# A change to a kernel

A Trainium2 kernel in Tile for eight cores. Each change is traced through the code before it is run; then its result is given, and at the end why.

## The inputs

From the reference program:

~~~python
kernel_name = 'mk_pixart_seq_d1_seqx_r2_87c654'
~~~

The reference program's inputs, by name, type and shape, before any split over the cores:

~~~text
x: bfloat16 [16, 224, 512]
cond_1024: bfloat16 [16, 512]
ctx_1024: bfloat16 [16, 750, 512]
L0_xcond_W_mod: bfloat16 [512, 3072]
L0_xcond_b_mod: bfloat16 [3072]
L0_xcond_W_qkv: bfloat16 [512, 1536]
L0_xcond_b_qkv: bfloat16 [1536]
L0_xcond_W_proj: bfloat16 [512, 512]
L0_xcond_b_proj: bfloat16 [512]
L0_xcond_W_qc: bfloat16 [512, 512]
L0_xcond_b_qc: bfloat16 [512]
L0_xcond_W_kvc: bfloat16 [512, 1024]
L0_xcond_b_kvc: bfloat16 [1024]
L0_xcond_W_cproj: bfloat16 [512, 512]
L0_xcond_b_cproj: bfloat16 [512]
L0_xcond_W_mlp1: bfloat16 [512, 2048]
L0_xcond_b_mlp1: bfloat16 [2048]
L0_xcond_W_mlp2: bfloat16 [2048, 512]
L0_xcond_b_mlp2: bfloat16 [512]
~~~

## The kernel

This version passes the check below. Lines that stand in the diff are not repeated here, as marked.

~~~python
import concourse.bass as bass
import concourse.tile as tile
from concourse import mybir
from concourse.masks import make_identity
from concourse.replica_groups import get_cc_xor_peer_info
BF = mybir.dt.bfloat16
F32 = mybir.dt.float32
AF = mybir.ActivationFunctionType
OP = mybir.AluOpType
PRE = "L0_xcond_"
R8 = ("core_a", "core_b", "hbm")
GROUPS = [list(range(8))]
N = 224
S = 750
KT = 125
HD = 32
SC = HD ** -0.5
def input_shard_spec():
    return {
        "x": (R8, None, None),
        "ctx_1024": (R8, None, None),
        PRE + "W_mod": (None, R8),
        PRE + "b_mod": (R8,),
    }
def kernel(tc, ins, outs):
    nc = tc.nc
    out = outs[0]
# ... lines 28 to 85 stand in the diff
            return rs, nm
        def stats(src, mv, i, np_):
# ... lines 88 to 351 stand in the diff
                    n = 0
                    for s in range(1, 8):
                        p = get_cc_xor_peer_info(arm.logical + s, s, node_id_4=arm.node_id_4)
                        n += bin(p.peer_dma_mask).count("1")
                    for i in range(4):
# ... lines 357 to 362 stand in the diff
~~~

## The check

Each version is built for the chip and then run in the instruction-level simulator with its race detector on. The run must end, and the outputs must be finite and agree with the reference within bounds. A version can fail by a data race, a semaphore race, a deadlock, NaN or inf, wrong values, a read of memory that it has not written, or a refusal by the build. The simulator fills memory that was never written with NaN and refuses most reads of bytes that still belong to an earlier tile. Tile gives a tile its slot at its first write; tiles of one tag take their slots in the order in which the code first writes them, while other ready work may be reordered; a deadlock over slots is found when the kernel is built.

## Change 1, to the kernel above

~~~diff
--- before.py
+++ after.py
@@ -28,58 +28,98 @@
     w = {k[len(PRE):]: v for k, v in ins.items() if k.startswith(PRE)}
     x_in, c_in, ctx_in = ins["x"], ins["cond_1024"], ins["ctx_1024"]
     V, A, G, T = nc.vector, nc.scalar, nc.gpsimd, nc.tensor
+    ET = mybir.EngineType
     with tc.tile_pool(name="per", bufs=1) as P, \
             tc.tile_pool(name="ov", bufs=1) as OV, \
             tc.tile_pool(name="wk", bufs=2) as K, \
-            tc.tile_pool(name="pt", bufs=3) as PTP, \
+            tc.tile_pool(name="pt", bufs=1) as PTP, \
             tc.psum_pool(name="psS", bufs=2) as psS, \
             tc.psum_pool(name="psO", bufs=1) as psO, \
             tc.psum_pool(name="psD", bufs=3) as psD:
+        gated = []
+        def load(dst, src, gate=True):
+            i = nc.sync.dma_start(out=dst, in_=src)
+            if gate:
+                gated.append(i)
         c16 = OV.tile([16, 512], BF, name="c16", offset=49152)
-        nc.sync.dma_start(out=c16[:], in_=c_in[:, :])
+        load(c16[:], c_in[:, :], False)
         Wmod = OV.tile([128, 4, 384], BF, name="Wmod", offset=49152 + 1024)
-        nc.sync.dma_start(out=Wmod[:], in_=w["W_mod"][:, :].rearrange("(kc p) n -> p kc n", p=128))
+        load(Wmod[:], w["W_mod"][:, :].rearrange("(kc p) n -> p kc n", p=128), False)
         rows = P.tile([35, 128], BF, name="rows")
         r128 = lambda ap: ap.rearrange("(r p) -> r p", p=128)
+        A.dma_start(out=rows[32:35, :], in_=r128(w["b_mod"][:]))
         A.dma_start(out=rows[0:4, :], in_=r128(w["b_qkv"][0:512]))
         A.dma_start(out=rows[4:8, :], in_=r128(w["b_qkv"][1024:1536]))
         A.dma_start(out=rows[8:12, :], in_=r128(w["b_qc"][:]))
         A.dma_start(out=rows[12:16, :], in_=r128(w["b_kvc"][512:1024]))
         A.dma_start(out=rows[16:32, :], in_=r128(w["b_mlp1"][:]))
-        A.dma_start(out=rows[32:35, :], in_=r128(w["b_mod"][:]))
-        x_sb = P.tile([128, 2, 2, 512], BF, name="x_sb")
-        nc.sync.dma_start(out=x_sb[:, :, 0, :], in_=x_in[:, 0:128, :].rearrange("b p d -> p b d"))
-        nc.sync.dma_start(out=x_sb[:, :, 1, :], in_=x_in[:, 96:224, :].rearrange("b p d -> p b d"))
-        ctx_sb = [OV.tile([KT, 6, 512], BF, name=f"ctx{b}", offset=6144 * b) for b in range(2)]
-        load_ctx = lambda b: nc.sync.dma_start(out=ctx_sb[b][:], in_=ctx_in[b, :, :].rearrange("(p t) d -> p t d", t=6))
-        load_ctx(0)
-        def wload(name, kin, nout, offset=None):
-            eng = nc.sync
+        ctx_sb = [[OV.tile([KT, 3, 512], BF, name=f"ctx{b}{h}", offset=6144 * b + 3072 * h) for h in range(2)] for b in range(2)]
+        def load_ctx(b, h, gate):
+            load(ctx_sb[b][h][:], ctx_in[b, :, :].rearrange("(p t) d -> p t d", t=6)[:, 3 * h:3 * h + 3, :], gate)
+        x_sb = [P.tile([128, 2, 512], BF, name=f"x_sb{b}") for b in range(2)]
+        def load_x(b, gate):
+            load(x_sb[b][:, 0, :], x_in[b, 0:128, :], gate)
+            load(x_sb[b][:, 1, :], x_in[b, 96:224, :], gate)
+        def wload(name, c0, c1, offset=None, gate=True):
+            kin = w[name].shape[0] // 128
             if offset is None:
-                t = P.tile([128, kin // 128, nout], BF, name="w_" + name)
+                t = P.tile([128, kin, c1 - c0], BF, name=f"w_{name}{c0}")
             else:
-                t = OV.tile([128, kin // 128, nout], BF, name="w_" + name, offset=offset)
-            eng.dma_start(out=t[:], in_=w[name][:, :].rearrange("(kc p) n -> p kc n", p=128))
+                t = OV.tile([128, kin, c1 - c0], BF, name=f"w_{name}{c0}", offset=offset)
+            load(t[:], w[name][:, c0:c1].rearrange("(kc p) n -> p kc n", p=128), gate)
             return t
-        Wqkv = wload("W_qkv", 512, 1536, 32768)
-        Wkvc = wload("W_kvc", 512, 1024, 24576)
-        load_ctx(1)
-        Wproj = wload("W_proj", 512, 512)
-        Wqc = wload("W_qc", 512, 512)
-        Wcproj = wload("W_cproj", 512, 512)
+        load_ctx(0, 0, False)
+        load_ctx(0, 1, False)
+        Wkc = wload("W_kvc", 0, 512, 24576, False)
+        load_x(0, False)
+        Wqk = wload("W_qkv", 0, 1024, 32768)
+        Wv = wload("W_qkv", 1024, 1536, 32768 + 8192)
+        Wvc = wload("W_kvc", 512, 1024, 24576 + 4096)
+        load_x(1, True)
+        Wproj = wload("W_proj", 0, 512)
         brow = P.tile([128, 3, 512], BF, name="brow")
         for i, n in enumerate(("b_proj", "b_cproj", "b_mlp2")):
-            nc.sync.dma_start(out=brow[:, i, :], in_=w[n][:].partition_broadcast(128))
-        Wm1 = wload("W_mlp1", 512, 2048)
-        Wm2 = wload("W_mlp2", 2048, 512)
+            load(brow[:, i, :], w[n][:].partition_broadcast(128))
+        Wqc = wload("W_qc", 0, 512)
+        load_ctx(1, 0, True)
+        load_ctx(1, 1, True)
+        Wcproj = wload("W_cproj", 0, 512)
+        Wm1 = wload("W_mlp1", 0, 2048)
+        Wm2 = wload("W_mlp2", 0, 512)
         ident = P.tile([128, 128], BF, name="ident")
         make_identity(nc, ident[:])
-        mhalf = P.tile([128, 12], F32, name="mhalf")
+        mhalf = P.tile([128, 4], F32, name="mhalf")
         V.memset(mhalf[:], -0.5)
+        ones = P.tile([128, 1], BF, name="ones")
+        V.memset(ones[:], 1.0)
+        rdall = P.tile([128, 16, 8], F32, name="rdall")
+        tasks, avail = [], {}
+        def add(name, cost, needs, fn, lat=900):
+            tasks.append((name, cost, needs, fn, lat))
+        clk = {"pe": 0, "act": 0}
+        def run_tasks():
+            todo = list(tasks)
+            tasks.clear()
+            while todo:
+                best = None
+                for i, (name, cost, needs, fn, lat) in enumerate(todo):
+                    if any(n not in avail for n in needs):
+                        continue
+                    t = max([avail[n] for n in needs], default=0)
+                    if best is None or t < best[0]:
+                        best = (t, i)
+                    if t <= clk["pe"]:
+                        best = (t, i)
+                        break
+                assert best is not None, [x[0] for x in todo][:5]
+                name, cost, needs, fn, lat = todo.pop(best[1])
+                clk["pe"] = max(clk["pe"], best[0]) + cost
+                fn()
+                avail.setdefault(name, clk["pe"] + lat)
         def rstd_nmr(mv, n, np_):
-            ve = K.tile([128, n], F32, name="ve", tag=f"ve{n}")
-            rs = K.tile([128, n], F32, name="rs", tag=f"rs{n}", bufs=4)
-            nm = K.tile([128, n], F32, name="nm", tag=f"nm{n}", bufs=4)
+            ve = K.tile([128, n], F32, name="ve", tag=f"ve{n}", bufs=4)
+            rs = K.tile([128, n], F32, name="rs", tag=f"rs{n}", bufs=6)
+            nm = K.tile([128, n], F32, name="nm", tag=f"nm{n}", bufs=6)
             V.tensor_scalar(out=ve[:np_], in0=mv[:np_, :, 1], scalar1=1e-6, scalar2=None, op0=OP.add)
             G.tensor_tensor(out=rs[:np_], in0=ve[:np_], in1=mhalf[:np_, :n], op=OP.pow)
             V.scalar_tensor_tensor(out=nm[:np_], in0=mv[:np_, :, 0], scalar=-1.0, in1=rs[:np_], op0=OP.mult, op1=OP.mult)
@@ -88,264 +128,366 @@
             st = K.tile([128, 6], F32, name="st", tag="st", bufs=4)
             V.bn_stats(st[:np_], src)
             V.bn_aggr(mv[:np_, i, :], st[:np_])
-        th = OV.tile([16, 512], F32, name="th", offset=49152 + 4096)
-        A.activation(th[:], c16[:], AF.Tanh, scale=0.5)
-        V.tensor_scalar(out=th[:], in0=th[:], scalar1=0.5, scalar2=0.5, op0=OP.mult, op1=OP.add)
-        sc16 = OV.tile([16, 512], BF, name="sc16", offset=49152 + 6144)
-        V.tensor_tensor(out=sc16[:], in0=th[:], in1=c16[:], op=OP.mult)
-        pt = psD.tile([128, 4, 16], BF, name="pst", tag="d")
-        for kc in range(4):
-            T.transpose(pt[:, kc, :], sc16[:, kc * 128:(kc + 1) * 128], ident[:16, :16])
-        sT = P.tile([128, 4, 16], BF, name="sT")
-        V.tensor_copy(sT[:], pt[:])
-        pv = psD.tile([128, 36], BF, name="psv", tag="d")
-        T.transpose(pv[:, 0:35], rows[:], ident[:35, :35])
+        def ln_tile(src):
+            mv = K.tile([128, 1, 2], F32, name="mv", tag="mv1", bufs=4)
+            stats(src, mv, 0, 128)
+            rs, nm = rstd_nmr(mv, 1, 128)
+            xn = K.tile([128, 512], BF, name="xn", tag="xn", bufs=4)
+            V.tensor_scalar(out=xn[:], in0=src, scalar1=rs[:, 0:1], scalar2=nm[:, 0:1], op0=OP.mult, op1=OP.add)
+            return xn
+        LO = (0, 96)
+        WD = (96, 128)
+        def transp_tile(xn, t):
+            pT = psD.tile([128, 4, 128], BF, name="pT", tag="d")
+            for kc in range(4):
+                T.transpose(pT[:, kc, 0:WD[t]], xn[:, kc * 128:(kc + 1) * 128], ident[:, 0:WD[t]])
+            return pT
+        st_ = {}
+        def mod_a():
+            pt = psD.tile([128, 4, 16], BF, name="pst", tag="d")
+            for kc in range(4):
+                T.transpose(pt[:, kc, :], c16[:, kc * 128:(kc + 1) * 128], ident[:16, :16])
+            th = K.tile([128, 4, 16], F32, name="th", tag="th", bufs=1)
+            A.activation(th[:], pt[:], AF.Tanh, scale=0.5)
+            sT = P.tile([128, 4, 16], BF, name="sT")
+            V.scalar_tensor_tensor(out=sT[:], in0=th[:], scalar=1.0, in1=pt[:], op0=OP.add, op1=OP.mult)
+            st_["sT"] = sT
         vecT = P.tile([128, 35], F32, name="vecT")
-        V.tensor_copy(vecT[:], pv[:, 0:35])
         bq, bv, bqc, bvc, bm1, bmod = (vecT[:, a:b] for a, b in ((0, 4), (4, 8), (8, 12), (12, 16), (16, 32), (32, 35)))
         mod_src = P.tile([128, 8, 3, 2], F32, name="mod_src")
-        pm = psD.tile([128, 3, 16], F32, name="psm", tag="d")
-        for m in range(3):
-            for kc in range(4):
-                T.matmul(pm[:, m, :], lhsT=Wmod[:, kc, m * 128:(m + 1) * 128], rhs=sT[:, kc, :], start=kc == 0, stop=kc == 3)
-        for m in range(3):
-            V.tensor_scalar(out=mod_src[:, :, m, :], in0=pm[:, m, :].rearrange("p (d b) -> p d b", b=2),
-                            scalar1=bmod[:, m:m + 1], scalar2=None, op0=OP.add)
         modT = P.tile([128, 8, 6], F32, name="modT")
-        with tc.collective(replica_groups=GROUPS, shared_outs=[modT[:]], sems=1) as cc:
-            inc = cc.remote_dma_broadcast_einops(modT[:], mod_src[:].rearrange("p d m b -> p d (m b)"),
-                                                 remote_sem=cc.sems[0], rearrange="R P S F -> S P R F")
-            cc.wait_inc(cc.sems[0], inc, acquire=[modT[:]])
-        mod = modT[:].rearrange("p r (m b) -> p (r m) b", b=2)
         modS = P.tile([128, 24, 2], F32, name="modS")
-        V.tensor_copy(modS[:], mod)
         sc1 = P.tile([128, 2, 4, 2], F32, name="sc1")
-        V.tensor_scalar(out=sc1[:, 0], in0=modS[:, 4:8, :], scalar1=1.0, scalar2=None, op0=OP.add)
-        V.tensor_scalar(out=sc1[:, 1], in0=modS[:, 16:20, :], scalar1=1.0, scalar2=None, op0=OP.add)
-        def ln_apply(src_tiles, np_, name):
-            n = len(src_tiles)
-            mv = K.tile([128, n, 2], F32, name="mv", tag=f"mv{n}")
-            for i, s in enumerate(src_tiles):
-                stats(s, mv, i, np_)
-            rs, nm = rstd_nmr(mv, n, np_)
-            res = []
-            for i, s in enumerate(src_tiles):
-                xn = K.tile([128, 512], BF, name="xn", tag="xn", bufs=4)
-                G.tensor_scalar(out=xn[:np_], in0=s, scalar1=rs[:np_, i:i + 1], scalar2=nm[:np_, i:i + 1], op0=OP.mult, op1=OP.add)
-                res.append(xn)
-            return res
-        def transp(tiles):
-            pT = psD.tile([128, 4, N], BF, name="pT", tag="d")
-            for kc in range(4):
-                T.transpose(pT[:, kc, 0:96], tiles[0][:, kc * 128:(kc + 1) * 128], ident[:, 0:96])
-                T.transpose(pT[:, kc, 96:224], tiles[1][:, kc * 128:(kc + 1) * 128], ident[:])
-            return pT
-        def modulate(pT, dst, b, si, shift0):
-            for kc in range(4):
-                V.tensor_scalar(out=dst[:, kc, :], in0=pT[:, kc, :], scalar1=sc1[:, si, kc, b:b + 1],
+        def mod_v():
+            pv = psD.tile([128, 36], BF, name="psv", tag="d")
+            T.transpose(pv[:, 0:35], rows[:], ident[:35, :35])
+            V.tensor_copy(vecT[:], pv[:, 0:35])
+        def mod_b():
+            pm = psD.tile([128, 3, 16], F32, name="psm", tag="d")
+            for m in range(3):
+                for kc in range(4):
+                    T.matmul(pm[:, m, :], lhsT=Wmod[:, kc, m * 128:(m + 1) * 128], rhs=st_["sT"][:, kc, :], start=kc == 0, stop=kc == 3)
+            for m in range(3):
+                li = V.tensor_scalar(out=mod_src[:, :, m, :], in0=pm[:, m, :].rearrange("p (d b) -> p d b", b=2),
+                                     scalar1=0.5, scalar2=bmod[:, m:m + 1], op0=OP.mult, op1=OP.add)
+            for g_ in gated:
+                tc.add_manual_dep(g_.ins, li.ins.name, mybir.DependencyInfo(mybir.DependencyClass.Sync, mybir.DependencyReason.DATA), reason="the exchange goes first")
+            with tc.collective(replica_groups=GROUPS, shared_outs=[modT[:]], sems=1) as cc:
+                inc = cc.remote_dma_broadcast_einops(modT[:], mod_src[:].rearrange("p d m b -> p d (m b)"),
+                                                     remote_sem=cc.sems[0], rearrange="R P S F -> S P R F")
+                cc.wait_inc(cc.sems[0], inc, acquire=[modT[:]])
+            V.tensor_copy(modS[:], modT[:].rearrange("p r (m b) -> p (r m) b", b=2))
+            V.tensor_scalar(out=sc1[:, 0], in0=modS[:, 4:8, :], scalar1=1.0, scalar2=None, op0=OP.add)
+            V.tensor_scalar(out=sc1[:, 1], in0=modS[:, 16:20, :], scalar1=1.0, scalar2=None, op0=OP.add)
+        def modulate(pT, dst, b, si, shift0, t):
+            for kc in range(4):
+                V.tensor_scalar(out=dst[:, kc, LO[t]:LO[t] + WD[t]], in0=pT[:, kc, 0:WD[t]], scalar1=sc1[:, si, kc, b:b + 1],
                                 scalar2=modS[:, shift0 + kc, b:b + 1], op0=OP.mult, op1=OP.add)
-        def row_bcast(colsT, dst, n=4):
-            rep = K.tile([128, 4, 128], BF, name="rep", tag="rep")
-            V.tensor_copy(rep[:], colsT.unsqueeze(2).broadcast_to([128, 4, 128]))
-            pg = psD.tile([128, 512], F32, name="pg", tag="d")
-            for kc in range(4):
-                T.matmul(pg[:, kc * 128:(kc + 1) * 128], lhsT=rep[:, kc, :], rhs=ident[:], start=True, stop=True)
-            V.tensor_copy(dst, pg[:])
-        x1p = [[P.tile([128, 512], F32, name=f"x1p{b}{t}") for t in range(2)] for b in range(2)]
+        x1 = [[P.tile([128, 512], F32, name=f"x1{b}{t}") for t in range(2)] for b in range(2)]
         gate_a = [P.tile([128, 512], BF, name=f"ga{b}") for b in range(2)]
         gate_m = [P.tile([128, 512], BF, name=f"gm{b}") for b in range(2)]
         Wpg = [P.tile([128, 4, 512], BF, name=f"Wpg{b}") for b in range(2)]
         bp = P.tile([128, 2, 512], F32, name="bp")
+        def row_bcast(cols, dst):
+            rep = K.tile([128, 4, 128], BF, name="rep", tag="rep")
+            G.tensor_copy(rep[:], cols.unsqueeze(2).broadcast_to([128, 4, 128]))
+            pg = psD.tile([128, 512], F32, name="pg", tag="d")
+            for kc in range(4):
+                T.matmul(pg[:, kc * 128:(kc + 1) * 128], lhsT=rep[:, kc, :], rhs=ident[:], start=True, stop=True)
+            V.tensor_copy(dst, pg[:])
         def vproj(bvcol, W, i):
             rep = K.tile([128, 4, 128], BF, name="rep", tag="rep")
-            V.tensor_copy(rep[:], bvcol.unsqueeze(2).broadcast_to([128, 4, 128]))
+            G.tensor_copy(rep[:], bvcol.unsqueeze(2).broadcast_to([128, 4, 128]))
             pb = psD.tile([128, 512], F32, name="pb", tag="d")
             for kc in range(4):
                 T.matmul(pb[:], lhsT=rep[:, kc, :], rhs=W[:, kc, :], start=kc == 0, stop=kc == 3)
             V.tensor_tensor(out=bp[:, i, :], in0=pb[:], in1=brow[:, i, :], op=OP.add)
+        def gate_task(b):
+            row_bcast(modS[:, 8:12, b], gate_a[b][:])
+            for kc in range(4):
+                G.tensor_tensor(out=Wpg[b][:, kc, :], in0=Wproj[:, kc, :], in1=gate_a[b][:], op=OP.mult)
+        def x1_init(b):
+            gb = K.tile([128, 512], F32, name="gb", tag="gb", bufs=1)
+            G.tensor_tensor(out=gb[:], in0=gate_a[b][:], in1=bp[:, 0, :], op=OP.mult)
+            for t in range(2):
+                G.tensor_tensor(out=x1[b][t][:], in0=x_sb[b][:, t, :], in1=gb[:], op=OP.add)
         ctxT = [OV.tile([128, 4, S], BF, name=f"ctxT{b}", offset=12288 + 6016 * b) for b in range(2)]
         kcT = [P.tile([128, 4, S], BF, name=f"kcT{b}") for b in range(2)]
         vc = [P.tile([KT, 6, 16, 33], BF, name=f"vc{b}") for b in range(2)]
-        def ctx_norm(b, eng_copy):
-            mv = K.tile([128, 6, 2], F32, name="mvc", tag="mvc")
-            for t in range(6):
-                stats(ctx_sb[b][:, t, :], mv, t, KT)
-            rs, nm = rstd_nmr(mv, 6, KT)
-            for t in range(6):
-                cn = K.tile([128, 512], BF, name="cn", tag="xn", bufs=4)
-                G.tensor_scalar(out=cn[:KT], in0=ctx_sb[b][:, t, :], scalar1=rs[:KT, t:t + 1], scalar2=nm[:KT, t:t + 1], op0=OP.mult, op1=OP.add)
-                pT = psD.tile([128, 4, 128], BF, name="pcT", tag="d")
-                for kc in range(4):
-                    T.transpose(pT[:, kc, 0:KT], cn[:KT, kc * 128:(kc + 1) * 128], ident[:KT, :KT])
-                eng_copy(ctxT[b][:, :, t * KT:(t + 1) * KT], pT[:, :, 0:KT])
-        def ctx_k(b, eng_copy):
-            for m in range(4):
-                for hf in range(2):
-                    pk = psD.tile([128, 375], F32, name="pk", tag="d")
-                    for kc in range(4):
-                        T.matmul(pk[:], lhsT=Wkvc[:, kc, m * 128:(m + 1) * 128], rhs=ctxT[b][:, kc, hf * 375:(hf + 1) * 375], start=kc == 0, stop=kc == 3)
-                    eng_copy(kcT[b][:, m, hf * 375:(hf + 1) * 375], pk[:])
-        def ctx_v(b, eng_copy):
+        cns = {}
+        def ctx_norm(b):
             G.memset(vc[b][:, :, :, 32:33], 1.0)
-            for t in range(6):
-                pv_ = psD.tile([KT, 512], F32, name="pvv", tag="d")
-                for kc in range(4):
-                    T.matmul(pv_[:], lhsT=ctxT[b][:, kc, t * KT:(t + 1) * KT], rhs=Wkvc[:, kc, 512:1024], start=kc == 0, stop=kc == 3)
-                eng_copy(vc[b][:, t, :, 0:32], pv_[:].rearrange("p (h d) -> p h d", d=32))
+            for h in range(2):
+                mv = K.tile([128, 3, 2], F32, name="mvc", tag="mvc")
+                for j in range(3):
+                    stats(ctx_sb[b][h][:, j, :], mv, j, KT)
+                rs, nm = rstd_nmr(mv, 3, KT)
+                for j in range(3):
+                    t = h * 3 + j
+                    cn = K.tile([128, 512], BF, name="cn", tag="cn", bufs=6)
+                    if b == 0 and j == 1:
+                        A.activation(cn[:KT], ctx_sb[b][h][:, j, :], AF.Identity, bias=nm[:KT, j:j + 1], scale=rs[:KT, j:j + 1])
+                    else:
+                        e = V if b == 0 and j == 2 else G
+                        e.tensor_scalar(out=cn[:KT], in0=ctx_sb[b][h][:, j, :], scalar1=rs[:KT, j:j + 1], scalar2=nm[:KT, j:j + 1], op0=OP.mult, op1=OP.add)
+                    cns[b, t] = cn
+        def copy_on(b):
+            return A.copy if b == 0 else V.tensor_copy
+        def ctx_T(b, t):
+            pT = psD.tile([128, 4, 128], BF, name="pcT", tag="d")
+            for kc in range(4):
+                T.transpose(pT[:, kc, 0:KT], cns[b, t][:KT, kc * 128:(kc + 1) * 128], ident[:KT, :KT])
+            copy_on(b if t % 2 else 1)(ctxT[b][:, :, t * KT:(t + 1) * KT], pT[:, :, 0:KT])
+        def ctx_k(b, m, hf):
+            pk = psD.tile([128, 375], F32, name="pk", tag="d")
+            for kc in range(4):
+                T.matmul(pk[:], lhsT=Wkc[:, kc, m * 128:(m + 1) * 128], rhs=ctxT[b][:, kc, hf * 375:(hf + 1) * 375], start=kc == 0, stop=kc == 3)
+            copy_on(b if m < 2 else 1)(kcT[b][:, m, hf * 375:(hf + 1) * 375], pk[:])
+        def ctx_v(b, t):
+            pv_ = psD.tile([KT, 512], F32, name="pvv", tag="d")
+            for kc in range(4):
+                T.matmul(pv_[:], lhsT=ctxT[b][:, kc, t * KT:(t + 1) * KT], rhs=Wvc[:, kc, :], start=kc == 0, stop=kc == 3)
+            V.tensor_copy(vc[b][:, t, :, 0:32], pv_[:].rearrange("p (h d) -> p h d", d=32))
         hT = [OV.tile([128, 4, N], BF, name=f"hT{b}", offset=45056 + 1792 * b) for b in range(2)]
         qT = [P.tile([128, 4, N], BF, name=f"qT{b}") for b in range(2)]
         kT = [P.tile([128, 4, N], BF, name=f"kT{b}") for b in range(2)]
         v1 = [P.tile([112, 2, 16, 33], BF, name=f"v1{b}") for b in range(2)]
-        def proj_T(dst, W, col0, src, bias):
+        xns = {}
+        def x_norm(b):
+            G.memset(v1[b][:, :, :, 32:33], 1.0)
+            for t in range(2):
+                xns[b, t] = ln_tile(x_sb[b][:, t, :])
+        def x_T(b, t):
+            modulate(transp_tile(xns[b, t], t), hT[b], b, 0, 0, t)
+        def proj_T(dst, W, col0, src, bias, mp):
+            pq = psD.tile([128, 2, N], F32, name="pq", tag="d")
+            for j in range(2):
+                c0 = col0 + (mp * 2 + j) * 128
+                for kc in range(4):
+                    T.matmul(pq[:, j, :], lhsT=W[:, kc, c0:c0 + 128], rhs=src[:, kc, :], start=kc == 0, stop=kc == 3)
+            if bias is None:
+                V.tensor_copy(dst[:, mp * 2:mp * 2 + 2, :], pq[:])
+            else:
+                V.tensor_tensor(out=dst[:, mp * 2:mp * 2 + 2, :], in0=pq[:],
+                                in1=bias[:, mp * 2:mp * 2 + 2].unsqueeze(2).broadcast_to([128, 2, N]), op=OP.add)
+        def self_v(b, t):
+            pv_ = psD.tile([112, 512], F32, name="pv1", tag="d")
+            for kc in range(4):
+                T.matmul(pv_[:], lhsT=hT[b][:, kc, t * 112:(t + 1) * 112], rhs=Wv[:, kc, :], start=kc == 0, stop=kc == 3)
+            V.tensor_copy(v1[b][:, t, :, 0:32], pv_[:].rearrange("p (h d) -> p h d", d=32))
+        qcT = [P.tile([128, 4, N], BF, name=f"qcT{b}") for b in range(2)]
+        operands = {("s", b): (qT[b], kT[b], v1[b], 112, 2) for b in range(2)}
+        operands.update({("c", b): (qcT[b], kcT[b], vc[b], KT, 6) for b in range(2)})
+        ats, pos = {}, {}
+        def normalise(po, at, g, rd):
+            V.reciprocal(rd.rearrange("p (t h) -> p t h", h=4), po[:, :, :, 32])
+            V.tensor_tensor(out=at[:, :, g * 128:(g + 1) * 128].rearrange("p t (h d) -> p t h d", d=32), in0=po[:, :, :, 0:32],
+                            in1=rd.rearrange("p (t h) -> p t h", h=4).unsqueeze(3).broadcast_to([128, 2, 4, 32]), op=OP.mult)
+        def at_tile(kind, b):
+            ats[kind, b] = K.tile([128, 2, 512], BF, name="at", tag="at")
+            return ats[kind, b]
+        def scores(kind, b, g, r):
+            q, k, vv, kt, nkt = operands[kind, b]
+            sp = [psS.tile([128, 2, 512], F32, name="sp", tag="sp") for _ in range(2)]
+            for c in range(2):
+                for h in range(4):
+                    T.matmul(sp[h // 2][:kt, h % 2, c * N:(c + 1) * N],
+                             lhsT=k[h * 32:(h + 1) * 32, g, (2 * r + c) * kt:(2 * r + c + 1) * kt],
+                             rhs=q[h * 32:(h + 1) * 32, g, :], start=True, stop=True)
+            pts = []
+            for hp in range(2):
+                PT = PTP.tile([128, 2, 2 * N], BF, name="PT", tag="PT", bufs=5)
+                A.activation(PT[:kt], sp[hp][:kt, :, 0:2 * N], AF.Exp, scale=SC)
+                pts.append(PT)
+            return pts
+        def values(kind, b, g, r, pts):
+            q, k, vv, kt, nkt = operands[kind, b]
+            if r == 0:
+                pos[0] = psO.tile([128, 2, 4, 33], F32, name="po", tag="po")
+                if g == 0:
+                    at_tile(kind, b)
+            po = pos[0]
+            first = r == 0
+            for h in range(4):
+                for c in range(2):
+                    for t in range(2):
+                        T.matmul(po[:, t, h, :], lhsT=pts[h // 2][:kt, h % 2, c * N + t * 96:c * N + t * 96 + 128],
+                                 rhs=vv[:, 2 * r + c, g * 4 + h, :], start=first,
+                                 stop=(r == nkt // 2 - 1 and c == 1), skip_group_check=True)
+                        first = False
+            if r == nkt // 2 - 1:
+                normalise(po, ats[kind, b], g, rdall[:, (4 if kind == "c" else 0) + b * 8 + g, :])
+                avail[f"at{kind}{b}{g}"] = clk["pe"] + 1300
+        def add_attention(kind, b, after):
+            rounds = operands[kind, b][4] // 2
+            hold = {}
+            n = rounds * 4
+            for i in range(n + 1):
+                g, r = divmod(i, rounds)
+                needs = list(after) if i == 0 else []
+                if i < n:
+                    needs += [f"q{kind}{b}{g // 2}"] + ([f"ks{b}{g // 2}"] if kind == "s" else [f"kc{b}{g}", f"kc{b}{g}a"])
+                if i:
+                    needs += [f"E{kind}{b}{i - 1}"]
+                    rp = (i - 1) % rounds
+                    needs += [f"v{kind}{b}{2 * rp}", f"v{kind}{b}{2 * rp + 1}"]
+                def fn(i=i, g=g, r=r):
+                    pts = None
+                    if i < n:
+                        pts = scores(kind, b, g, r)
+                        clk["act"] = max(clk["act"], clk["pe"] - 400) + 1650
+                        avail[f"E{kind}{b}{i}"] = clk["act"] + 150
+                    if i:
+                        gp, rp = divmod(i - 1, rounds)
+                        values(kind, b, gp, rp, hold.pop(i - 1))
+                    hold[i] = pts
+                add(f"A{kind}{b}{i}", 450 * (i < n) + 400 * (i > 0), needs, fn, 0)
+            return [f"A{kind}{b}{n}"]
+        aTs, qns = {}, {}
+        def at_T(kind, b, g):
+            if g == 0:
+                aTs[kind, b] = K.tile([128, 4, N], BF, name="aT", tag="aT")
+            pT = psD.tile([128, N], BF, name="paT", tag="d")
+            at = ats[kind, b]
+            for t in range(2):
+                T.transpose(pT[:, LO[t]:LO[t] + WD[t]], at[:, t, g * 128:(g + 1) * 128], ident[:, 0:WD[t]])
+            V.tensor_copy(aTs[kind, b][:, g, :], pT[:])
+        def out_proj(aT, W, dst, t):
+            pp = psD.tile([128, 512], F32, name="pp", tag="d")
+            for kc in range(4):
+                T.matmul(pp[:], lhsT=aT[:, kc, t * 96:t * 96 + 128], rhs=W[:, kc, :], start=kc == 0, stop=kc == 3)
+            V.tensor_tensor(out=dst[:], in0=pp[:], in1=dst[:], op=OP.add)
+        def mid_proj(b, t):
+            out_proj(aTs["s", b], Wpg[b], x1[b][t], t)
+            xns["m", b, t] = ln_tile(x1[b][t][:])
+            G.tensor_tensor(out=x1[b][t][:], in0=x1[b][t][:], in1=bp[:, 1, :], op=OP.add)
+        def mid_T(b, t):
+            if t == 0:
+                qns[b] = K.tile([128, 4, N], BF, name="qn", tag="qn")
+            pT = transp_tile(xns["m", b, t], t)
+            V.tensor_copy(qns[b][:, :, LO[t]:LO[t] + WD[t]], pT[:, :, 0:WD[t]])
+        h2T = [OV.tile([128, 4, N], BF, name=f"h2T{b}", offset=1792 * b) for b in range(2)]
+        hid = [OV.tile([128, 16, N], BF, name=f"hid{b}", offset=32768 + 7168 * b) for b in range(2)]
+        gbm = [P.tile([128, 512], F32, name=f"gbm{b}") for b in range(2)]
+        def gatem_task(b):
+            row_bcast(modS[:, 20:24, b], gate_m[b][:])
+            G.tensor_tensor(out=gbm[b][:], in0=gate_m[b][:], in1=brow[:, 2, :], op=OP.mult)
+        def post_proj(b, t):
+            out_proj(aTs["c", b], Wcproj, x1[b][t], t)
+            xns["p", b, t] = ln_tile(x1[b][t][:])
+            G.tensor_tensor(out=x1[b][t][:], in0=x1[b][t][:], in1=gbm[b][:], op=OP.add)
+        def post_T(b, t):
+            modulate(transp_tile(xns["p", b, t], t), h2T[b], b, 1, 12, t)
+        phs = {}
+        def mlp1(b, mp):
+            if mp % 2 == 0:
+                phs[0] = psS.tile([128, 2, 512], F32, name="ph", tag="sp")
+            for j in range(2):
+                m = mp * 2 + j
+                ph = phs[0][:, mp % 2, j * N:(j + 1) * N]
+                for kc in range(4):
+                    T.matmul(ph, lhsT=Wm1[:, kc, m * 128:(m + 1) * 128], rhs=h2T[b][:, kc, :], start=kc == 0, stop=kc == 3)
+                A.activation(hid[b][:, m, :], ph, AF.Gelu_apprx_tanh, bias=bm1[:, m:m + 1])
+        ys = [[OV.tile([128, 512], BF, name=f"ys{b}{t}", offset=49152 + 2048 * b + 1024 * t) for t in range(2)] for b in range(2)]
+        def mlp2(b, t):
+            py = psD.tile([128, 512], F32, name="py", tag="d")
+            for kc in range(16):
+                T.matmul(py[:], lhsT=hid[b][:, kc, t * 96:t * 96 + 128], rhs=Wm2[:, kc, :], start=kc == 0, stop=kc == 15)
+            yt = OV.tile([128, 512], F32, name=f"yt{b}{t}", offset=47104)
+            V.tensor_tensor(out=yt[:], in0=py[:], in1=gate_m[b][:], op=OP.mult)
+            V.tensor_tensor(out=ys[b][t][:], in0=yt[:], in1=x1[b][t][:], op=OP.add)
+        ext = dict(L_c=2300, L_rows=2500, L_mod=3800, L_wkc=7200, mod=12000, L_wqk=13500, L_wv=15000, L_wvc=16500, L_x1=17500, L_wp=19000,
+                   L_br=20000, L_wqc=21500, L_ctx1=24000, L_wcp=25500, L_wm=35000)
+        avail.update(ext)
+        for t in range(6):
+            avail[f"cn0{t}"] = 6500 + 700 * t
+        avail["xn0"] = 11500
+        def add_mid(b):
+            for g in range(4):
+                add(f"aTs{b}{g}", 140, [f"ats{b}{g}"], lambda g=g: at_T("s", b, g), 400)
+            for t in range(2):
+                add(f"mp{b}{t}", 1050, [f"aTs{b}{g}" for g in range(4)] + [f"wpg{b}", f"x1i{b}", "bp1"], lambda t=t: mid_proj(b, t), 3200)
+            for t in range(2):
+                add(f"mT{b}{t}", 270, [f"mp{b}{t}"], lambda t=t: mid_T(b, t), 500)
             for mp in range(2):
-                pq = psD.tile([128, 2, N], F32, name="pq", tag="d")
-                for j in range(2):
-                    c0 = col0 + (mp * 2 + j) * 128
-                    for kc in range(4):
-                        T.matmul(pq[:, j, :], lhsT=W[:, kc, c0:c0 + 128], rhs=src[:, kc, :], start=kc == 0, stop=kc == 3)
-                if bias is None:
-                    V.tensor_copy(dst[:, mp * 2:mp * 2 + 2, :], pq[:])
-                else:
-                    V.tensor_tensor(out=dst[:, mp * 2:mp * 2 + 2, :], in0=pq[:],
-                                    in1=bias[:, mp * 2:mp * 2 + 2].unsqueeze(2).broadcast_to([128, 2, N]), op=OP.add)
-        def qkv(b):
-            proj_T(qT[b], Wqkv, 0, hT[b], bq)
-            proj_T(kT[b], Wqkv, 512, hT[b], None)
-            G.memset(v1[b][:, :, :, 32:33], 1.0)
-            for t in range(2):
-                pv_ = psD.tile([112, 512], F32, name="pv1", tag="d")
-                for kc in range(4):
-                    T.matmul(pv_[:], lhsT=hT[b][:, kc, t * 112:(t + 1) * 112], rhs=Wqkv[:, kc, 1024:1536], start=kc == 0, stop=kc == 3)
-                V.tensor_copy(v1[b][:, t, :, 0:32], pv_[:].rearrange("p (h d) -> p h d", d=32))
-        def attention(q, k, vv, kt, nkt, at):
+                add(f"qc{b}{mp}", 920, [f"mT{b}0", f"mT{b}1", "L_wqc"], lambda mp=mp: proj_T(qcT[b], Wqc, 0, qns[b], bqc, mp))
+        def add_post(b):
             for g in range(4):
-                po = psO.tile([128, 2, 4, 33], F32, name="po", tag="po")
-                first = True
-                for r in range(nkt // 2):
-                    sp = [psS.tile([128, 2, 512], F32, name="sp", tag="sp") for _ in range(2)]
-                    for c in range(2):
-                        for h in range(4):
-                            T.matmul(sp[h // 2][:kt, h % 2, c * N:(c + 1) * N],
-                                     lhsT=k[h * 32:(h + 1) * 32, g, (2 * r + c) * kt:(2 * r + c + 1) * kt],
-                                     rhs=q[h * 32:(h + 1) * 32, g, :], start=True, stop=True)
-                    for hp in range(2):
-                        PT = PTP.tile([128, 2, 2 * N], BF, name="PT", tag="PT", bufs=4)
-                        A.activation(PT[:kt], sp[hp][:kt, :, 0:2 * N], AF.Exp, scale=SC)
-                        for hh in range(2):
-                            h = hp * 2 + hh
-                            for c in range(2):
-                                for t in range(2):
-                                    T.matmul(po[:, t, h, :], lhsT=PT[:kt, hh, c * N + t * 96:c * N + t * 96 + 128],
-                                             rhs=vv[:, 2 * r + c, g * 4 + h, :], start=first,
-                                             stop=(r == nkt // 2 - 1 and c == 1), skip_group_check=True)
-                                    first = False
-                rd = K.tile([128, 2, 4], F32, name="rd", tag="rd")
-                V.reciprocal(rd[:], po[:, :, :, 32])
+                add(f"aTc{b}{g}", 140, [f"atc{b}{g}"], lambda g=g: at_T("c", b, g), 400)
+            for t in range(2):
+                add(f"pp{b}{t}", 1050, [f"aTc{b}{g}" for g in range(4)] + [f"gm{b}", "L_wcp"], lambda t=t: post_proj(b, t), 3200)
+            for t in range(2):
+                add(f"pT{b}{t}", 270, [f"pp{b}{t}"], lambda t=t: post_T(b, t), 900)
+        def add_qkv(b):
+            for t in range(2):
+                add(f"xT{b}{t}", 270, ["xn0" if b == 0 else "x_norm1", "mod"], lambda t=t: x_T(b, t), 900)
+            h = [f"xT{b}0", f"xT{b}1"]
+            for mp in range(2):
+                add(f"qs{b}{mp}", 920, h + ["L_wqk"], lambda mp=mp: proj_T(qT[b], Wqk, 0, hT[b], bq, mp))
+                add(f"ks{b}{mp}", 920, h + ["L_wqk"], lambda mp=mp: proj_T(kT[b], Wqk, 512, hT[b], None, mp))
+                if mp == 0:
+                    for t in range(2):
+                        add(f"vs{b}{t}", 1050, h + ["L_wv"], lambda t=t: self_v(b, t))
+        def add_ctx_T(b):
+            for t in range(6):
+                add(f"cT{b}{t}", 270, [f"cn0{t}" if b == 0 else "ctx_norm1"], lambda t=t: ctx_T(b, t), 600)
+        def add_k(b, ms):
+            for m in ms:
+                for hf in range(2):
+                    add(f"kc{b}{m}" if hf else f"kc{b}{m}a", 770, [f"cT{b}{t}" for t in range(3 * hf, 3 * hf + 3)] + ["L_wkc"],
+                        lambda m=m, hf=hf: ctx_k(b, m, hf))
+        def add_v(b):
+            for t in range(6):
+                add(f"vc{b}{t}", 1050, [f"cT{b}{t}", "L_wvc"], lambda t=t: ctx_v(b, t))
+        with tc.manual_schedule(engines={ET.PE, ET.Activation}):
+            add("mod_a", 200, ["L_c"], mod_a, 600)
+            add("mod_v", 60, ["L_rows"], mod_v, 300)
+            add("mod_b", 700, ["mod_a", "mod_v", "L_mod"], mod_b, 300)
+            run_tasks()
+            ctx_norm(0)
+            x_norm(0)
+            after = []
+            for kind, b in (("s", 0), ("s", 1), ("c", 0), ("c", 1)):
+                after = add_attention(kind, b, after)
+            for kind, b in (("s", 0), ("s", 1), ("c", 0), ("c", 1)):
+                (add_mid if kind == "s" else add_post)(b)
+            add_ctx_T(0)
+            add_qkv(0)
+            add_k(0, range(1))
+            add("x_norm1", 0, ["L_x1", "qs00"], lambda: x_norm(1), 2500)
+            add("bp0", 1050, ["L_wp", "L_br"], lambda: vproj(bv, Wproj, 0), 800)
+            add("wpg0", 300, ["mod", "L_wp"], lambda: gate_task(0), 5500)
+            add("x1i0", 0, ["bp0", "wpg0"], lambda: x1_init(0), 3500)
+            add_v(0)
+            add_k(0, range(1, 4))
+            add_qkv(1)
+            add("bp1", 1050, ["L_wcp", "L_br"], lambda: vproj(bvc, Wcproj, 1), 800)
+            add("wpg1", 300, ["mod", "L_wp"], lambda: gate_task(1), 5500)
+            add("x1i1", 0, ["bp0", "wpg1"], lambda: x1_init(1), 3500)
+            add("ctx_norm1", 0, ["L_ctx1"], lambda: ctx_norm(1), 4000)
+            add("gm0", 300, ["mod", "L_br"], lambda: gatem_task(0), 1500)
+            add("gm1", 300, ["mod", "L_br"], lambda: gatem_task(1), 1500)
+            add_ctx_T(1)
+            add_k(1, range(1))
+            add_v(1)
+            add_k(1, range(1, 4))
+            for b in range(2):
+                for mp in range(8):
+                    add(f"m1{b}{mp}", 920, [f"pT{b}0", f"pT{b}1", "L_wm", "Ac112"], lambda b=b, mp=mp: mlp1(b, mp))
+            run_tasks()
+            every = OV.tile([128, 4, 8, 512], BF, name="every", offset=0)
+            for b in range(2):
                 for t in range(2):
-                    V.tensor_tensor(out=at[t][:, g * 128:(g + 1) * 128].rearrange("p (h d) -> p h d", d=32), in0=po[:, t, :, 0:32],
-                                    in1=rd[:, t, :].unsqueeze(2).broadcast_to([128, 4, 32]), op=OP.mult)
-        def at_tiles():
-            return [K.tile([128, 512], BF, name="at", tag=f"at{t}") for t in range(2)]
-        def to_T(tiles, name):
-            pT = transp(tiles)
-            d = K.tile([128, 4, N], BF, name=name, tag=name)
-            V.tensor_copy(d[:], pT[:])
-            return d
-        x1 = x1p
-        x2 = x1p
-        qcT = [P.tile([128, 4, N], BF, name=f"qcT{b}") for b in range(2)]
-        h2T = P.tile([128, 4, 2, N], BF, name="h2T")
-        hid = OV.tile([128, 16, 2 * N], BF, name="hid", offset=32768)
-        def out_proj(aT, W, add, dst):
-            for t in range(2):
-                pp = psD.tile([128, 512], F32, name="pp", tag="d")
-                for kc in range(4):
-                    T.matmul(pp[:], lhsT=aT[:, kc, t * 96:t * 96 + 128], rhs=W[:, kc, :], start=kc == 0, stop=kc == 3)
-                V.tensor_tensor(out=dst[t][:], in0=pp[:], in1=add[t][:], op=OP.add)
-        def front(b):
-            xs = ln_apply([x_sb[:, b, t, :] for t in range(2)], 128, "x")
-            modulate(transp(xs), hT[b], b, 0, 0)
-            qkv(b)
-        def gates(b):
-            row_bcast(modS[:, 8:12, b], gate_a[b][:])
-            row_bcast(modS[:, 20:24, b], gate_m[b][:])
-            for kc in range(4):
-                G.tensor_tensor(out=Wpg[b][:, kc, :], in0=Wproj[:, kc, :], in1=gate_a[b][:], op=OP.mult)
-            gb = K.tile([128, 512], F32, name="gb", tag="gb", bufs=1)
-            G.tensor_tensor(out=gb[:], in0=gate_a[b][:], in1=bp[:, 0, :], op=OP.mult)
-            for t in range(2):
-                G.tensor_tensor(out=x1p[b][t][:], in0=x_sb[:, b, t, :], in1=gb[:], op=OP.add)
-        def self_attn(b):
-            at = at_tiles()
-            attention(qT[b], kT[b], v1[b], 112, 2, at)
-            return at
-        def mid(b, at):
-            aT = to_T(at, "aT")
-            out_proj(aT, Wpg[b], x1p[b], x1[b])
-            xs = ln_apply([x1[b][t][:] for t in range(2)], 128, "x1")
-            qn = to_T(xs, "qn")
-            proj_T(qcT[b], Wqc, 0, qn, bqc)
-            for t in range(2):
-                G.tensor_tensor(out=x1[b][t][:], in0=x1[b][t][:], in1=bp[:, 1, :], op=OP.add)
-        def cross_attn(b):
-            at = at_tiles()
-            attention(qcT[b], kcT[b], vc[b], KT, 6, at)
-            return at
-        def post(b, at):
-            aT = to_T(at, "aT")
-            out_proj(aT, Wcproj, x1[b], x2[b])
-            xs = ln_apply([x2[b][t][:] for t in range(2)], 128, "x2")
-            modulate(transp(xs), h2T[:, :, b, :], b, 1, 12)
-            gb = K.tile([128, 512], F32, name="gb", tag="gb", bufs=1)
-            G.tensor_tensor(out=gb[:], in0=gate_m[b][:], in1=brow[:, 2, :], op=OP.mult)
-            for t in range(2):
-                G.tensor_tensor(out=x2[b][t][:], in0=x2[b][t][:], in1=gb[:], op=OP.add)
-        vcp = V.tensor_copy
-        front(0)
-        vproj(bv, Wproj, 0)
-        vproj(bvc, Wcproj, 1)
-        gates(0)
-        sa0 = self_attn(0)
-        front(1)
-        gates(1)
-        ctx_norm(0, A.copy)
-        ctx_k(0, A.copy)
-        ctx_v(0, vcp)
-        mid(0, sa0)
-        sa1 = self_attn(1)
-        ca0 = cross_attn(0)
-        mid(1, sa1)
-        ctx_norm(1, vcp)
-        ctx_k(1, vcp)
-        ctx_v(1, vcp)
-        post(0, ca0)
-        ca1 = cross_attn(1)
-        post(1, ca1)
-        for m in range(16):
-            ph = psD.tile([128, 2 * N], F32, name="ph", tag="d")
-            for kc in range(4):
-                T.matmul(ph[:], lhsT=Wm1[:, kc, m * 128:(m + 1) * 128], rhs=h2T[:, kc, :, :].rearrange("p b n -> p (b n)"), start=kc == 0, stop=kc == 3)
-            A.activation(hid[:, m, :], ph[:], AF.Gelu_apprx_tanh, bias=bm1[:, m:m + 1])
-        every = OV.tile([128, 4, 8, 512], BF, name="every", offset=0)
-        ys = OV.tile([128, 4, 512], BF, name="ys", offset=49152)
-        for b in range(2):
-            for t in range(2):
-                i = b * 2 + t
-                py = psD.tile([128, 512], F32, name="py", tag="d")
-                for kc in range(16):
-                    T.matmul(py[:], lhsT=hid[:, kc, b * N + t * 96:b * N + t * 96 + 128], rhs=Wm2[:, kc, :], start=kc == 0, stop=kc == 15)
-                yt = K.tile([128, 512], F32, name="yt", tag="yt")
-                V.tensor_tensor(out=yt[:], in0=py[:], in1=gate_m[b][:], op=OP.mult)
-                V.tensor_tensor(out=ys[:, i, :], in0=yt[:], in1=x2[b][t][:], op=OP.add)
+                    mlp2(b, t)
         oview = out[:, :, :].rearrange("(r b) n d -> b n r d", b=2)
         with tc.collective(replica_groups=GROUPS, shared_outs=[every[:]], sems=4) as cc:
-            for arm in tc.SwitchCoreId([mybir.EngineType.Pool, mybir.EngineType.SP]):
+            for arm in tc.SwitchCoreId([ET.Pool, ET.SP]):
                 r = arm.logical % 8
                 if r:
                     p = get_cc_xor_peer_info(arm.logical, r, node_id_4=arm.node_id_4)
                     for i in range(4):
                         lo = 32 * (i % 2)
-                        cc.remote_dma(every[lo:, i, r, :], ys[lo:, i, :], remote_sem=cc.sems[i], pid=p.peer_pid,
+                        cc.remote_dma(every[lo:, i, r, :], ys[i // 2][i % 2][lo:, :], remote_sem=cc.sems[i], pid=p.peer_pid,
                                       routing_id=p.peer_routing_id, dma_engine_mask=p.peer_dma_mask)
                 else:
                     cc.wait_entry_barrier(synchronizes=[every[:]])
@@ -357,6 +499,6 @@
                         b, t = divmod(i, 2)
                         lo = 32 * t
                         rows_ = slice(0, 128) if t == 0 else slice(128, 224)
-                        nc.sync.dma_start(out=oview[b, rows_, 0:1], in_=ys[lo:, i:i + 1, :])
+                        nc.sync.dma_start(out=oview[b, rows_, 0], in_=ys[b][t][lo:, :])
                         cc.wait_inc(cc.sems[i], n, acquire=[every[:, i]])
                         nc.sync.dma_start(out=oview[b, rows_, 1:8], in_=every[lo:, i, 1:8, :])
~~~

### Trace

1. Hunks in order.
- Loads: `load` collects gated DMAs. ctx, x, W_qkv and W_kvc are split into smaller tiles at OV offsets. `mhalf` shrinks to 4 columns; `ones` and `rdall` are new.
- `run_tasks` picks the Python order in which code is emitted. The `ve`, `rs` and `nm` rings grow.
- Modulation: transpose first, then tanh; 0.5 is folded into `mod_b`; a manual dependency runs between gated loads and `li`.
- Attention becomes skewed tasks (`scores` of i, then `values` of i-1). PT has 5 slots, `at` becomes one tile, and MLP1 uses tag `sp`.
- `h2T`, `hid`, `yt` and `ys` sit in OV, and the last exchange reads `ys[i // 2][i % 2]`.

2. OV bytes.
- ctx00, ctx01, ctx10 and ctx11 take 3072 each over 0..12288. ctxT takes 12288..18288 and 18304..24304.
- Wkc takes 24576..28672 and Wvc ..32768. Wqk takes 32768..40960 and Wv ..45056. hT takes 45056..48640.
- c16 takes 49152..50176 and Wmod ..53248.
- Later tenants: h2T 0..3584, hid 32768..47104, yt 47104..49152, ys 49152..53248, `every` 0..32768.

Does a later tenant get written in the code before an earlier one's last read? h2T0 and h2T1 replace ctx00/ctx01, which `ctx_norm(0)` read at the start. hid replaces Wqk, Wv and part of hT, and the `m1` tasks need `"Ac112"`, after every projection. yt replaces hT1's tail after `self_v(1)`. Every old tenant's last access is emitted earlier, so Tile's release edges point one way.

3. Space is tight, so it is added in bytes with 32-byte padding.
- P weights and rows: 256+4096+4096+3072+4096+4096+16384+16384 = 52480.
- Small tiles (ident, mhalf, ones, rdall, sT, vecT, mod_src, modT, modS, sc1): 256+32+32+512+128+160+192+192+192+64 = 1760.
- x1 8192, gates 4096, Wpg 8192, bp 4096, kcT 12032, vc 12672, qT+kT+qcT 10752, v1 4224, gbm 4096 = 68352.
- P totals 122592.
- K: th 256, ve 256, rs 384, nm 384, st 128, mv1 128, mvc 64, xn 4096, cn 6144, rep 2048, gb 2048, at 4096, aT 3584, qn 3584 = 27200.
- PT: 5 × 1792 = 8960. OV: 53248.

The sum is 212000. The Trainium skill's SBUF page gives 224 KiB less 16 KiB, which is about 208 KiB. It fits with about 800 bytes over.

4. PSUM. `sp` is two banks × 2 slots = 4, `po` is 1, tag `d` is 3: eight in all. Each head's scores go to `sp[h // 2][:kt, h % 2, ...]`, one bank per row tile, so different row tiles never share a bank.

5. Accumulation in `po`: does splitting by round break the start flag? `first = r == 0` makes only the first matmul of round 0 clear the bits. Later column groups find clear bits and overwrite; rounds 1 and 2 add. The PSUM page allows exactly this idiom on disjoint columns. In `mlp1`, j=1's start clears the bank's bits only after j=0's four matmuls are complete.

6. Ring PT and `sp`. At i=0 two PTs are made; at i=1 two more while pair 0 is held, then `values` reads pair 0. Live peak is 4 of 5. At the last trip, i=n makes none. Both `sp` tiles are read by Exp in the same `scores` call. `"Ac112"` keeps `ph` after the last scores. All eight `m1` tasks of b=0 have identical needs, so they keep list order and `phs[0]` pairs stay together.

7. Other rings.
- `cn` has 6: `ctx_norm(1)` needs only `L_ctx1` (24000), not `cT0t`. Could it be emitted first? The `cT0t` needs are 6500 to 10000, and the picker takes ready or earliest work, so all six precede it.
- `at` and `aT` have 2: c0 reuses s0's slot; c0's scores need `qc00`, which needs `mT0t`, `mp0t` and `aTs0g`. c1 follows s1 likewise.
- `xn` has 4: mid tiles follow the x transposes through self attention; post tiles follow `mT`.
- Each tag `d` tile lives inside one task.

8. Needs against reads. `f"q{kind}{b}{g // 2}"` matches `qs` and `qc`; `kc{b}{g}` with its `a` twin covers both 375-column halves; `v{kind}{b}{2 * rp}` matches `vs` and `vc`. `mp` needs `wpg`, `x1i` and `bp1`; `pp` needs `gm`, which writes both `gate_m` and `gbm`. The ones columns are set in `x_norm` and `ctx_norm`, emitted before the values tasks. None of these consumers is left without its producer's name.

9. Gated loads. If the loads wait for `li`, does `li` wait for a gated load? `li` needs c16, Wmod, `rows` and `ident`. c16 and Wmod are ungated and first on sync; `rows` comes from `A.dma_start`. The other ungated loads also precede the first gated one, so a blocked SP queue holds nothing that `li` needs. With the edge read the other way, `li` waits for loads that depend on nothing later. Neither reading closes a cycle.

10. Arithmetic. `sT` holds (tanh(c/2)+1)·c and `mod_b` multiplies by 0.5 then adds `bmod`: this is SiLU followed by the projection. x1 takes self output, then LN, then `bp[:, 1]`; cross output, then LN, then `gbm`; then gated MLP2. That is the old order. Rows 0..95 come from t=0 and 96..223 from t=1, by `LO` and `WD`. `rdall` rows are 0–3, 8–11 for s and 4–7, 12–15 for c, distinct.

11. Operand legality. GpSimd's moved work (`rep`, `gb`, `cn`) reads SBUF only. `copy_on` returns ACT or Vector for PSUM reads. `scalar_tensor_tensor` in `mod_a` has one PSUM tensor. ACT Identity takes `[P,1]` bias and scale, which the ScalarE page permits. `normalise` also reads one PSUM tensor, with three free dimensions.

12. Final exchange. `ys[i // 2][i % 2]` agrees with `divmod(i, 2)`; `[lo:, :]` gives 128 or 96 rows against `rows_`. `every` still has `wait_entry_barrier(synchronizes=[every[:]])`, with the collective covering its old tenants.

13. Weighing. No certain or schedule-dependent fault emerged. The riskiest points are the margin of about 800 bytes, the reversed-looking manual dependency, and `cn` reuse by `ctx_norm(1)`; the last is closed by the availability 24000 against at most 10000 for `cn0t`. The forecast is that the version passes.

Verdict before the run: it passes the check (chance of passing: 79 in 100).

### Result

The version passed the check.

## Why change 1 passed

A near version read memory that it had not written, or went out of bounds:

~~~text
concourse.bass_interp.WorkerFailure: Worker process crashed during simulation: 1 (exit code 1)
Worker 1 raised RuntimeError: Attempt to read data for sbuf tensor ys00_210 (id: 67) accessed memory that's potentially conflicting with
- c16_115 (line 44, id: 6)
~~~

From that version to this one:

~~~diff
--- before.py
+++ after.py
@@ -319,5 +319,5 @@
                 normalise(po, ats[kind, b], g, rdall[:, (4 if kind == "c" else 0) + b * 8 + g, :])
                 avail[f"at{kind}{b}{g}"] = clk["pe"] + 1300
-        def add_attention(kind, b):
+        def add_attention(kind, b, after):
             rounds = operands[kind, b][4] // 2
             hold = {}
@@ -325,5 +325,5 @@
             for i in range(n + 1):
                 g, r = divmod(i, rounds)
-                needs = []
+                needs = list(after) if i == 0 else []
                 if i < n:
                     needs += [f"q{kind}{b}{g // 2}"] + ([f"ks{b}{g // 2}"] if kind == "s" else [f"kc{b}{g}", f"kc{b}{g}a"])
@@ -342,5 +342,6 @@
                         values(kind, b, gp, rp, hold.pop(i - 1))
                     hold[i] = pts
-                add(f"A{kind}{b}{i}", 450 * (i < n) + 400 * (i > 0), needs, fn)
+                add(f"A{kind}{b}{i}", 450 * (i < n) + 400 * (i > 0), needs, fn, 0)
+            return [f"A{kind}{b}{n}"]
         aTs, qns = {}, {}
         def at_T(kind, b, g):
@@ -374,5 +375,4 @@
         def post_proj(b, t):
             out_proj(aTs["c", b], Wcproj, x1[b][t], t)
-            V.tensor_copy(ys[b][t][:, 0:448], qcT[b][:,2*t:2*t+2,:])
             xns["p", b, t] = ln_tile(x1[b][t][:])
             G.tensor_tensor(out=x1[b][t][:], in0=x1[b][t][:], in1=gbm[b][:], op=OP.add)
@@ -396,5 +396,5 @@
             yt = OV.tile([128, 512], F32, name=f"yt{b}{t}", offset=47104)
             V.tensor_tensor(out=yt[:], in0=py[:], in1=gate_m[b][:], op=OP.mult)
-            pass
+            V.tensor_tensor(out=ys[b][t][:], in0=yt[:], in1=x1[b][t][:], op=OP.add)
         ext = dict(L_c=2300, L_rows=2500, L_mod=3800, L_wkc=7200, mod=12000, L_wqk=13500, L_wv=15000, L_wvc=16500, L_x1=17500, L_wp=19000,
                    L_br=20000, L_wqc=21500, L_ctx1=24000, L_wcp=25500, L_wm=35000)
@@ -447,6 +447,7 @@
             ctx_norm(0)
             x_norm(0)
+            after = []
             for kind, b in (("s", 0), ("s", 1), ("c", 0), ("c", 1)):
-                add_attention(kind, b)
+                after = add_attention(kind, b, after)
             for kind, b in (("s", 0), ("s", 1), ("c", 0), ("c", 1)):
                 (add_mid if kind == "s" else add_post)(b)
~~~

The place that the near version broke is the reuse of `c16`'s bytes by `ys`. `c16` is [16, 512] in bf16 at `offset=49152`, so it holds 49152 to 50176 on partitions 0 to 15. `ys00` is [128, 512] in bf16 at the same offset and covers exactly those bytes. The exchange reads whole rows, through `ys[i // 2][i % 2][lo:, :]` and `in_=ys[b][t][lo:, :]`.

In this version `mlp2` writes `out=ys[b][t][:]`, all 512 columns on all 128 partitions, before either read. `c16`'s last printed reader, the transposes of `mod_a`, comes earlier in the code, so Tile can order the new write behind it.

The near version has `pass` there. Its only write to `ys` is `V.tensor_copy(ys[b][t][:, 0:448], qcT[b][:,2*t:2*t+2,:])`, 2 × 224 = 448 columns or 896 bytes. The last 64 columns, 128 bytes, were never taken over, and on partitions 0 to 15 they still belonged to `c16`. The message names that pair, `ys00` and `c16`.

The deciding rule is the check's own: most reads of bytes that still belong to an earlier tile are refused, as this one was. Chip behaviour: not run.

The trace in hindsight. The forecast was right. Step 2 carried it only partly: it placed `c16` and `ys` on the same bytes and tested that old tenants are used up first, but did not ask whether `ys` is written in full. Step 12 checked only the indices and row counts of its reads, and step 13's list of risks leaves the reuse out.

Step 11 is false in "GpSimd's moved work (`rep`, `gb`, `cn`)": `gb` and `cn` were already computed on `G` before the change, and only `rep` moved to it, from `V`; part of `cn` for b=0 moved off `G`, to `A` and `V`. Step 1 is false in placing the split x tiles at OV offsets: `x_sb` is made by `P.tile` without an offset, as step 3 itself counts it.

The 212000 bytes of step 3 recount exactly, about 800 under the limit, and the pass settles that the build fits. It also settles that the manual dependency of step 9 closes no cycle, though not which way it points.

To carry over. When a tile is laid over an earlier tile's bytes at a fixed offset and later read whole, check that its writes cover every byte read, as well as that the earlier tile's readers come first.
